# A change to a kernel

A Trainium2 kernel in Tile. Each change is traced through the code before it is run; then its result is given, and at the end why.

## The inputs

From the reference program:

~~~python
kernel_name = 'mk_pixart_seq_d1_seqx_r4_5fe24f'
~~~

The reference program's inputs, by name, type and shape:

~~~text
x: float32 [16, 256, 256]
cond_1024: float32 [16, 256]
ctx_1024: float32 [16, 256, 256]
L0_xcond_W_mod: float32 [256, 1536]
L0_xcond_b_mod: float32 [1536]
L0_xcond_W_qkv: float32 [256, 768]
L0_xcond_b_qkv: float32 [768]
L0_xcond_W_proj: float32 [256, 256]
L0_xcond_b_proj: float32 [256]
L0_xcond_W_qc: float32 [256, 256]
L0_xcond_b_qc: float32 [256]
L0_xcond_W_kvc: float32 [256, 512]
L0_xcond_b_kvc: float32 [512]
L0_xcond_W_cproj: float32 [256, 256]
L0_xcond_b_cproj: float32 [256]
L0_xcond_W_mlp1: float32 [256, 1024]
L0_xcond_b_mlp1: float32 [1024]
L0_xcond_W_mlp2: float32 [1024, 256]
L0_xcond_b_mlp2: float32 [256]
~~~

## The kernel

This version passes the check below. Parts that the changes do not touch are left out, as marked.

~~~python
from collections import defaultdict
from itertools import islice, zip_longest
from contextlib import ExitStack
import concourse.bass as bass
import concourse.tile as tile
from concourse import mybir
from concourse.masks import make_identity
from concourse._compat import with_exitstack
F32 = mybir.dt.float32
F32R = mybir.dt.float32r
AF = mybir.ActivationFunctionType
ALU = mybir.AluOpType
AX = mybir.AxisListType
P = 128
EPS = 1e-6
@with_exitstack
def pixart_block(
    ctx: ExitStack,
    tc: tile.TileContext,
    x, cond, ctxt,
    W_mod, b_mod, W_qkv, W_proj, b_proj, W_qc, W_kvc,
    W_cproj, b_cproj, W_mlp1, W_mlp2, b_mlp2, bias_rows,
    out,
):
    nc = tc.nc
    B, N, H = x.shape
    NH = 16
    HD = H // NH
    SCALE = HD ** -0.5
    NT = N // P
    KC = H // P
    MLP = W_mlp1.shape[1]
    NF = MLP // P
    class InOrder:
        def __init__(self, eng, on):
            self.eng, self.on = eng, on
        def __getattr__(self, op):
            f = getattr(self.eng, op)
            def issue(*a, **k):
                i = f(*a, **k)
                return tc.keep_in_program_order(i) if self.on else i
            return issue
    E_ = {'M': ((-17, -12, -10, -1, 1), (0, 3, 4, 7, 9), (8, 11, 13, 15)), 'CUT': 8, 'LN': {'s': 'pool', 'c': 'pool', 'q': 'pool'}, 'ON': (1, 1, 1), 'L0': -16, 'L1': 1, 'S0': -7, 'A0': 0, 'T0': 1, 'H': (7, 11, 14, 15), 'S1': 5, 'A1': 7, 'L2': 9, 'T1': 9, 'S2': 32, 'AP': 23, 'DV': (0, 1), 'HP': (1, 0), 'BZ': {}, 'AV': {1: [(1, 2), (1, 3)], 9: [(0, 0), (0, 1)]}, 'AHEAD': (0, 0, 0, 0, 0, 2), 'W1P': [(-9, 1), (-8, 1), (-7, 1), (-6, 1), (-5, 1), (-5, 5), (-4, 1), (-4, 3), (-4, 5), (-3, 1), (-3, 3), (-3, 5), (-2, 1)], 'W2P': [(-4, 7), (-3, 0), (-3, 4), (-3, 6), (-3, 7), (-2, 2), (-2, 4), (-2, 6), (-1, 0), (-1, 1)], 'XP': 1, 'IL': 1, 'MF': 0, 'SH': 4, 'RAMP': 1, 'HA': 1, 'MP': 16, 'W': (7, 1, 0, 0), 'PRE': 'z0qp z0kp load rest ld2 one0 silu b12 brow L0a turn L0b b4 L0d scale T0t sc1 hik lok L1a T0h L1b T0l b4 shift hiq K0a L1d bk loq K0m K0h K0x0 K0x1 K0y0p K0y1p T1t K0l T1h K0l0 K0l1 bq T1l Q0a Q0m Q0h Q0x0 Q0y0p Q0x1 Q0y1p Q0l Q0l0 Q0l1 z1kp z1qp K1a K1b hiv lov Q1a Q1b K1x0 K1x1 K1y0 K1y1 K1l K1l0 K1l1 Q1x0 Q1x1 Q1y0 Q1y1 Q1l Q1l0 Q1l1 L2a L2b L2c V0a V0b bv b5 ld3', 'SL': {(-1, 0): 'V1a', (-1, 1): 'T2t T2h T2p vone z2kp z2qp', (-1, 2): 'V1b', (-1, 3): 'rest', (-1,4): 'M0 rest one1 ld4', (-1, 5): 'K2a L3a', (-1, 6): 'K2m L3b L3p L3c', (-1, 7): 'd3 one2 rest', (0, 0): 'd6 rest', (0, 1): 'rest', (0, 2): 'd3', (0, 4): 'rest', (1, 0): 'rest', (1, 2): 'rest', (1, 4): 'rest', (30, 0): 'd3', (30, 1): 'd2', (30, 2): 'd3', (30, 5): 'd3', (31, 1): 'd2'}}
    PE = InOrder(nc.tensor, True)
    ACT, DVE, POOL, SP = (InOrder(e, True) for e in (nc.scalar, nc.vector, nc.gpsimd, nc.sync))
    const = ctx.enter_context(tc.tile_pool(name="const", bufs=1))
    work = ctx.enter_context(tc.tile_pool(name="work", bufs=2))
    dram = ctx.enter_context(tc.tile_pool(name="dram", bufs=2, space=bass.MemoryType.DRAM))
    psum = ctx.enter_context(tc.tile_pool(name="psum", bufs=2, space=bass.MemoryType.PSUM))
    LONG, SHORT = "gen", "tr"
    ps_turn = [0]
    def ps_gen(name, tag=None):
        if tag is None and ps_turn[0] is not None:
            ps_turn[0] ^= 1
            tag = (SHORT, LONG)[ps_turn[0]]
        tag = tag or SHORT
        return psum.tile([P, 512], F32, tag=tag, name=name, bufs=2)
    wz = const.tile([P, P], F32, name="wz")
    DVE.memset(wz, 0.0)
    ident = const.tile([P, P], F32, name="ident")
    make_identity(nc, ident)
    mhalf = const.tile([P, 2], F32, name="mhalf")
    POOL.memset(mhalf, -0.5)
    big = [const.tile([P, 2, 8, N], F32R, name=f"big{i}") for i in range(3)]
    vts = [const.tile([P, NT, NH, 32], F32, name=f"v{i}") for i in range(3)]
    wself = const.tile([P, 16, H], F32R, name="wself")
    ones = const.tile([8, N], F32, name="ones")
    DVE.memset(ones, 1.0)
    BMOD, BQKV, BQC, BKVC, BM1 = 0, 12, 18, 20, 24
    ct_ = work.tile([B, 2, H], F32, tag="qkh", name="c_sb", bufs=3)
    c_sb, th = ct_[:, 0], ct_[:, 1]
    SP.dma_start(c_sb, cond)
    X = {}
    def tok(ap, b):
        return ap[b].rearrange("(t p) h -> p t h", p=P)
    def load_x(b):
        X[b] = work.tile([P, NT, H], F32, tag="x", name=f"x_{b}", bufs=5)
        SP.dma_start(X[b], tok(x, b))
    brow = const.tile([32, P], F32, name="brow")
    def stage(w_ap, c0, name, tag="pt", bufs=5, t=None, q=SP):
        if t is None:
            t = work.tile([P, KC, H], F32, tag=tag, name=name, bufs=bufs)
        q.dma_start(t, w_ap[:, c0:c0 + H].rearrange("(k p) c -> p k c", p=P))
        return t
    def split(hi, lo, src, eng=POOL, hp=0):
        (DVE, POOL, ACT)[E_['HP'][hp]].tensor_copy(hi, src) if E_['HP'][hp] < 2 else ACT.copy(hi, src)
        eng.tensor_tensor(lo, src, hi, ALU.subtract)
    def wtile(name, c):
        return [const.tile([P, KC, c], F32R, name=f"{name}{s}") for s in ("h", "l")]
# ... lines 90 to 92 left out
    cpT = const.tile([P, 12, B], F32, name="cpT")
    bqkv = const.tile([P, 6, B], F32, name="bqkv")
    sc1 = const.tile([P, 2, 2, B], F32, name="sc1")
    bT = const.tile([P, 32], F32, name="bT")
    sT = const.tile([P, KC, B], F32, name="sT")
    cb = const.tile([P, H], F32, name="cb")
    gd = dram.tile([B, 4, H], F32, name="gd", bufs=1)
    cd = dram.tile([1, H], F32, name="cd", bufs=1)
    st = psum.tile([P, 2, 512], F32, tag="st", name="st", bufs=1)
    sp = psum.tile([P, 2, 512], F32, tag="s", name="s", bufs=1)
    spots = []
    def cols(dst, src, rhs, bias, name):
        pst = st[:, len(spots) % 2, 2 * B * len(spots):]
        spots.append(name)
        n = 0
        for w in src:
            for t in range(w.shape[2] // P):
                for k in range(KC):
                    PE.matmul(pst[:, n * B:(n + 1) * B], w[:, k, t * P:(t + 1) * P], rhs[:, k],
                              start=(k == 0), stop=(k == KC - 1))
                n += 1
        DVE.tensor_tensor(dst, pst[:, :n * B].rearrange("p (n b) -> p n b", b=B),
                          bias.unsqueeze(2).to_broadcast([P, n, B]), ALU.add)
    def cols_wide(dst, w, lhs, bias, name):
        row = work.tile([B, H], F32, tag="xg", name=f"row_{name}")
        pst = ps_gen(f"ps_{name}")
        for k in range(KC):
            PE.matmul(pst[:B, :H], lhs[:, k], w[:, k], start=(k == 0), stop=(k == KC - 1))
        ACT.copy(row, pst[:B, :H])
        yield
        pst = ps_gen(f"psc_{name}")
        for n in range(KC):
            PE.transpose(pst[:, n * B:(n + 1) * B], row[:, n * P:(n + 1) * P], ident[:B, :B])
        DVE.tensor_tensor(dst, pst[:, :KC * B].rearrange("p (n b) -> p n b", b=B),
                          bias.unsqueeze(2).to_broadcast([P, KC, B]), ALU.add)
    def busy(n, where):
        for _ in range(n):
            PE.matmul(where[:, :P], wz, wz, start=True, stop=True)
    ts = [work.tile([P, 2, KC, H], F32, tag="pt", name=f"wf{i}", bufs=5) for i in range(3)]
    wm0, wm1, wk, wq, wv = (ts[i // 2][:, i % 2] for i in range(5))
    dummy = const.tile([P, 2], F32, name="dummy")
    def f_load():
        X[0] = work.tile([P, NT, H], F32, tag="x", name="x_0", bufs=5)
        ACT.dma_start(X[0], tok(x, 0))
        stage(W_mod, H, "", t=wm1)
        SP.dma_start(brow, bias_rows)
        stage(W_qkv, H, "", t=wk)
        stage(W_mod, 0, "", t=wm0)
        stage(W_qkv, 0, "", t=wq)
        load_x(1)
        stage(W_qkv, 2 * H, "", t=wv)
    def f_silu():
        ACT.activation(dummy, mhalf, AF.Tanh)
        ACT.activation(th, c_sb, AF.Tanh, scale=0.5)
        DVE.scalar_tensor_tensor(th, th, 1.0, c_sb, ALU.add, ALU.mult)
    def f_turn():
        pst = st[:, 1, 480:]
        for k in range(KC):
            PE.transpose(pst[:, k * B:(k + 1) * B], th[:, k * P:(k + 1) * P], ident[:B, :B])
        ACT.mul(sT.rearrange("p k b -> p (k b)"), pst[:, :KC * B], 0.5)
    def f_brow():
        pst = sp[:, 1, :32]
        PE.transpose(pst[:, :32], brow, ident[:32, :32])
        ACT.copy(bT, pst[:, :32])
    def f_scale():
        cols(cpT[:, 2:4], [wm1], sT, bT[:, BMOD + 2:BMOD + 4], "scale")
    def f_sc1():
        DVE.tensor_scalar(sc1[:, 0], cpT[:, 2:4], 1.0, None, ALU.add)
    def f_shift():
        cols(cpT[:, 0:2], [wm0], sT, bT[:, BMOD:BMOD + 2], "shift")
    def f_b(i):
        w = (wq, wk, wv)[i]
        cols(bqkv[:, 2 * i:2 * i + 2], [w], cpT, bT[:, BQKV + 2 * i:BQKV + 2 * i + 2], "b" + "qkv"[i])
    def f_hi(i):
        ACT.copy((Wq, Wk, Wv)[i][0], (wq, wk, wv)[i])
    def f_lo(i):
        w = (Wq, Wk, Wv)[i]
        (POOL if i < 2 else DVE).tensor_tensor(w[1], (wq, wk, wv)[i], w[0], ALU.subtract)
    def setup_rest():
        gb = work.tile([B, 2, 2, H], F32, tag="pt", name="gb", bufs=5)
        gA, bb = gb[:, 0], gb[:, 1]
        bc = const.tile([1, H], F32, name="bc")
# ... lines 175 to 180 left out
        pst = ps_gen("ps_ga")
# ... lines 182 to 185 left out
        pst = ps_gen("ps_pb")
# ... lines 187 to 192 left out
        pst = ps_gen("ps_cb")
# ... lines 194 to 213 left out
    def layernorm(src, name):
        o = Box()
        def stats():
            o.st = work.tile([P, NT, 6], F32, tag="bnst", name=f"st_{name}")
            for t in range(NT):
                DVE.bn_stats(o.st[:, t], src()[:, t])
        def rstd(power=True):
            o.mv = work.tile([P, NT, 2], F32, tag="bnmv", name=f"mv_{name}")
            for t in range(NT):
                DVE.bn_aggr(o.mv[:, t], o.st[:, t])
            o.rs = work.tile([P, NT], F32, tag="rstd", name=f"rs_{name}")
            DVE.tensor_scalar(o.rs, o.mv[:, :, 1], EPS, None, ALU.add)
            if power:
                o.pow()
        def pow():
            POOL.tensor_tensor(o.rs, o.rs, mhalf, ALU.pow)
        def apply(eng=E_['LN'].get(name[0])):
            o.xn = work.tile([P, NT, H], F32, tag="xn", name=f"xn_{name}", bufs=3)
            if eng == "act":
                nb = work.tile([P, NT], F32, tag="nb", name=f"nb_{name}")
                DVE.scalar_tensor_tensor(nb, o.mv[:, :, 0], -1.0, o.rs, ALU.mult, ALU.mult)
            for t in range(NT):
                if eng == "act":
                    ACT.activation(o.xn[:, t], src()[:, t], AF.Identity, bias=nb[:, t:t + 1],
                                   scale=o.rs[:, t:t + 1])
                else:
                    (DVE if eng == "dve" else POOL).tensor_scalar(
                        o.xn[:, t], src()[:, t], o.mv[:, t, 0:1], o.rs[:, t:t + 1],
                        ALU.subtract, ALU.mult)
        o.steps, o.pow = [stats, rstd, apply], pow
        return o
    def transposed(src, name, scale=None, pool=False):
        o = Box()
        def turn():
            o.ps = ps_gen(f"psT_{name}", SHORT)
            for f in range(KC):
                for t in range(NT):
                    PE.transpose(o.ps[:, f * N + t * P:f * N + (t + 1) * P],
                                 src()[:, t, f * P:(f + 1) * P], ident)
        def high():
            hi = work.tile([P, KC, N], F32R, tag="xTh", name=f"xTh_{name}", bufs=5)
            lo = work.tile([P, KC, N], F32R, tag="xTl", name=f"xTl_{name}", bufs=5)
            o.xT = (hi, lo)
            if scale is None:
                ACT.copy(hi.rearrange("p k n -> p (k n)"), o.ps)
            else:
                for f in range(KC):
                    ACT.activation(hi[:, f], o.ps[:, f * N:(f + 1) * N], AF.Identity, scale=scale[f])
        def low():
            hi, lo = o.xT
            if scale is None:
                DVE.tensor_tensor(lo.rearrange("p k n -> p (k n)"), o.ps,
                                  hi.rearrange("p k n -> p (k n)"), ALU.subtract)
            else:
                for f in range(KC):
                    DVE.scalar_tensor_tensor(lo[:, f], o.ps[:, f * N:(f + 1) * N], scale[f],
                                             hi[:, f], ALU.mult, ALU.subtract)
        def low_pool():
            hi, lo = o.xT
            y = work.tile([P, KC, N], F32, tag="y", name=f"y_{name}", bufs=2)
            if scale is None:
                ACT.copy(y.rearrange("p k n -> p (k n)"), o.ps)
            else:
                for f in range(KC):
                    ACT.activation(y[:, f], o.ps[:, f * N:(f + 1) * N], AF.Identity, scale=scale[f])
            POOL.tensor_tensor(lo, y, hi, ALU.subtract)
        o.parts = [turn, high, low]
        o.low_pool = low_pool
        o.turn, o.high, o.low = turn, high, low_pool if pool else low
        return o
    def mm3(dst, W, f, xT):
        n = 0
        for k in range(KC):
            for a, b in ((W[0], xT[0]), (W[0], xT[1]), (W[1], xT[0])):
                PE.matmul(dst, a[:, k, f * P:(f + 1) * P], b[:, k],
                          start=(n == 0), stop=(n == 3 * KC - 1))
                n += 1
    def mm3_tok(dst, xT, t, W, kn=KC, start=True, stop=True):
        n = 0
        for k in range(kn):
            for a, b in ((xT[0], W[0]), (xT[0], W[1]), (xT[1], W[0])):
                PE.matmul(dst, a[:, k, t * P:(t + 1) * P], b[:, k],
                          start=(start and n == 0), stop=(stop and n == 3 * kn - 1))
                n += 1
    def lane(o, half):
        rows = slice(half * 64, half * 64 + 64)
        for low in (False, True):
            for f in range(2):
                for k in range(KC):
                    for a, b in (((1, 0),) if low else ((0, 0), (0, 1))):
                        xT, W = o.src.xT, o.W
                        x_, w_ = xT[a][rows, k], W[b][rows, k]
                        if o.tok:
                            x_ = x_[:, f * P:(f + 1) * P]
                        else:
                            w_ = w_[:, f * P:(f + 1) * P]
                        PE.matmul(o.ps[:, f * N:(f + 1) * N], *((x_, w_) if o.tok else (w_, x_)),
                                  start=o.fresh, stop=(half == 1 and low and k == KC - 1),
                                  skip_group_check=True)
                        o.fresh = False
                        yield
    def lanes(x, y):
        if x:
            x.ps, x.fresh = ps_gen(f"ps_{x.name}", LONG), True
        return zip_longest(*(lane(o, half) for half, o in enumerate((x, y)) if o))
    def run(steps, n=12):
        for _ in islice(steps, n):
            pass
    def to_stack(W, src, bias, dst, which, name):
        o = Box()
        lo_row = (2, 1)[which]
        o.W, o.src, o.tok, o.name = W, src, False, name
        def first():
            o.ps = ps_gen(f"ps_{name}", LONG)
            mm3(o.ps[:, 0:N], W, 0, src.xT)
        def third():
            mm3(o.ps[:, N:], W, 1, src.xT)
        def second():
            third()
            high()
        def high():
            o.hi = work.tile([P, KC, N], F32R, tag="qkh", name=f"h_{name}", bufs=3)
            for f in range(KC):
                ACT.activation(o.hi[:, f], o.ps[:, f * N:(f + 1) * N], AF.Identity, bias=bias[f])
        def low():
            o.lo = work.tile([P, KC, N], F32R, tag="qkl", name=f"l_{name}", bufs=3)
            for f in range(KC):
                DVE.scalar_tensor_tensor(o.lo[:, f], o.ps[:, f * N:(f + 1) * N], bias[f], o.hi[:, f],
                                         ALU.add, ALU.subtract)
        def low_pool():
            o.lo = work.tile([P, KC, N], F32R, tag="qkl", name=f"l_{name}", bufs=3)
            y = work.tile([P, KC, N], F32, tag="A", name=f"y_{name}", bufs=1)
            for f in range(KC):
                ACT.activation(y[:, f], o.ps[:, f * N:(f + 1) * N], AF.Identity, bias=bias[f])
            POOL.tensor_tensor(o.lo, y, o.hi, ALU.subtract)
        def send(f, part, q=SP):
            row = f * 64 + ((0, 3 - lo_row)[part] if part < 2 else lo_row)
            q.dma_start(dst[row:row + 4 * HD - 3:4].bitcast(F32), (o.hi if part < 2 else o.lo)[:, f].bitcast(F32))
        def send_all():
            for part in range(3):
                for f in range(KC):
                    send(f, part)
        o.send = send
        o.parts = [first, second, low]
        o.third = third
        o.low_pool = low_pool
        o.high, o.low = high, low
        o.send_high = lambda: [send(f, part) for part in range(2) for f in range(KC)]
        o.send_low = lambda: [send(f, 2) for f in range(KC)]
        o.steps = [first, second, lambda: (low(), send_all())]
        return o
    def to_v(W, src, vt, name):
        o = Box()
        o.W, o.src, o.tok, o.name = W, src, True, f"v_{name}"
        def first():
            o.ps = ps_gen(f"psv_{name}", SHORT)
            mm3_tok(o.ps[:, 0:H], src.xT, 0, W)
        def second():
            mm3_tok(o.ps[:, H:], src.xT, 1, W)
            keep()
        def keep():
            ACT.copy(vt[:, :, :, 0:HD], o.ps.rearrange("p (t h i) -> p t h i", t=NT, h=NH))
        o.steps = [first, second]
        o.keep = keep
        return o
    X1 = {}
    G = {}
    X2d = dram.tile([B, N, H], F32, name="x2d", bufs=1)
    def load(u):
        if u.kind == "s":
            load_x(u.b)
        else:
            u.ct = work.tile([P, NT, H], F32, tag="c", name=f"c_{u.b}")
            SP.dma_start(u.ct, tok(ctxt, u.b))
    def bc_t(ap):
        return ap.unsqueeze(1).to_broadcast([P, NT, H])
    def build_pre(u):
        b = u.b
        u.mx = None
        if u.kind == "s":
            ln = layernorm(lambda: X[b], f"s{b}")
            u.ln = [ln]
            T = transposed(lambda: ln.xn, f"s{b}", [sc1[:, 0, f, b:b + 1] for f in range(KC)])
            u.T = [T]
            u.K = to_stack(Wk, T, [bqkv[:, 2 + f, b:b + 1] for f in range(KC)], u.k, 1, f"k{b}")
            u.Q = to_stack(Wq, T, [bqkv[:, f, b:b + 1] for f in range(KC)], u.q, 0, f"q{b}")
            u.V = to_v(Wv, T, u.v, f"s{b}")
        else:
            lc = layernorm(lambda: u.ct, f"c{b}")
            lx = layernorm(lambda: X1[b], f"q{b}")
            u.ln = [lc, lx]
            Tc = transposed(lambda: lc.xn, f"c{b}", pool=True)
            Tx = transposed(lambda: lx.xn, f"q{b}", pool=True)
            u.T = [Tc, Tx]
            u.K = to_stack(Wkc, Tc, [bT[:, BKVC + f:BKVC + f + 1] for f in range(KC)], u.k, 1, f"kc{b}")
            u.Q = to_stack(Wqc, Tx, [bT[:, BQC + f:BQC + f + 1] for f in range(KC)], u.q, 0, f"qc{b}")
            u.V = to_v(Wvc, Tc, u.v, f"c{b}")
    def build_post(u):
        b, name = u.b, f"{u.kind}{u.b}"
        W = Wp if u.kind == "s" else Wcp
        o = Box()
        def begin():
            if u.kind == "c":
                return
            G[b] = work.tile([P, 2, H], F32, tag="g", name=f"g_{b}", bufs=3)
            SP.dma_start(G[b].rearrange("p a h -> p (a h)"),
                         gd[b, 0:2].rearrange("a h -> (a h)").partition_broadcast(P))
        def gate():
            if u.kind == "c":
                return
            o.xg = work.tile([P, NT, H], F32, tag="xg", name=f"xg_{b}")
            POOL.tensor_tensor(o.xg, X[b], bc_t(G[b][:, 1]), ALU.add)
        def turn(hf):
            o.ps = ps_gen(f"psA{hf}_{name}", SHORT)
            for t in range(NT):
                for r in range(2):
                    PE.transpose(o.ps[:, (2 * t + r) * P:(2 * t + r + 1) * P],
                                 u.oT[hf][:, r, t * P:(t + 1) * P], ident)
        def norm(hf):
            if hf == 0:
                o.A = work.tile([P, NT, H], F32, tag="A", name=f"A_{name}", bufs=1)
            pv = o.ps.rearrange("p (x h c) -> p x h c", x=4, h=4)
            rc = work.tile([P, 4, 4, 1], F32, tag="rc", name=f"rc{hf}_{name}")
            DVE.reciprocal(rc, pv[:, :, :, HD:HD + 1])
            A = o.A.rearrange("p t (r f) -> p (t r) f", r=2)[:, :, 64 * hf:64 * hf + 64]
            DVE.tensor_tensor(A.rearrange("p x (h i) -> p x h i", h=4),
                              pv[:, :, :, 0:HD], rc.to_broadcast([P, 4, 4, HD]), ALU.mult)
        aT = transposed(lambda: o.A, f"a{name}", pool=True)
        def proj(half):
            if half == 0:
                o.ps = ps_gen(f"psP_{name}")
            for t in range(NT):
                for k in range(KC):
                    for a, b in (((1, 0),) if half else ((0, 0), (0, 1))):
                        PE.matmul(o.ps[:, t * H:(t + 1) * H], aT.xT[a][:, k, t * P:(t + 1) * P], W[b][:, k],
                                  start=(half == t == k == b == 0), stop=(half == 1 and t == NT - 1 and k == KC - 1),
                                  skip_group_check=True)
        def end():
            t1 = work.tile([P, NT, H], F32, tag="t1", name=f"t1_{name}")
            o.t1 = t1
            ACT.copy(t1.rearrange("p t h -> p (t h)"), o.ps)
        def add():
            t1 = o.t1
            if u.kind == "s":
                POOL.tensor_tensor(t1, t1, bc_t(G[b][:, 0]), ALU.mult)
                X1[b] = work.tile([P, NT, H], F32, tag="x1", name=f"x1_{b}", bufs=5)
                POOL.tensor_tensor(X1[b], o.xg, t1, ALU.add)
            else:
                POOL.tensor_tensor(t1, t1, X1[b], ALU.add)
                o.out = t1
        def store():
            if u.kind == "c":
                SP.dma_start(tok(X2d, b), o.out)
        o.W, o.src, o.tok, o.name = W, aT, True, f"P_{name}"
        o.aT, o.begin, o.gate, o.turn, o.norm, o.proj, o.end, o.add, o.store = aT, begin, gate, turn, norm, proj, end, add, store
        u.post = o
        o.hurry = u.kind == "s" and b in (0, B - 1)
    def heads(g):
        return [(par, 2 * g + j) for j in range(2) for par in range(2)]
    turn_of_s = [0]
    def s_tile(u, g, par, t, bank=None, home=sp):
        alone = bank is None
        if alone:
            turn_of_s[0] ^= 1
            bank = turn_of_s[0]
        apart = isinstance(home, tuple)
        for j in range(2):
            PE.matmul((home[bank] if apart else home[:, bank])[:, j * N:(j + 1) * N],
                      u.q[par * 64:par * 64 + 63, 2 * g + j, t * P:(t + 1) * P],
                      u.k[par * 64:par * 64 + 63, 2 * g + j, :], start=True, stop=True)
            if j == 0:
                yield
        if u.mx is None:
            u.mx = work.tile([P, 2, 2, 4, NT], F32, tag="mx", name=f"mx_{u.n}", bufs=3)
        mx = u.mx.rearrange("p f r a t -> p r f a t")
        a = slice(2 * (g % 2), 2 * (g % 2) + 2)
        if alone or apart:
            src = home[bank] if apart else sp[:, bank]
            DVE.tensor_reduce(mx[:, par, g // 2, a, t], src.rearrange("p (j n) -> p j n", j=2),
                              AX.X, ALU.max)
        elif bank == 1:
            DVE.tensor_reduce(mx[:, :, g // 2, a, t], home.rearrange("p r (j n) -> p r j n", j=2),
                              AX.X, ALU.max)
        yield
    def m_part(u, hf):
        pst = ps_gen(f"psm_{u.n}_{hf}", SHORT)
        PE.transpose(pst[:16, :P], u.mx[:, hf].rearrange("p r a t -> p (r a t)"), ident)
        m = work.tile([16, P], F32R, tag="m", name=f"m_{u.n}_{hf}", bufs=1)
        ACT.mul(m, pst[:16, :P], -1.0)
        for par in range(2):
            SP.dma_start(u.q[par * 64 + 63:par * 64 + 64, 4 * hf:4 * hf + 4, :].bitcast(F32),
                         m[par * 8:(par + 1) * 8].bitcast(F32))
    def t_part(u, pair, par, st):
        for c in range(NT):
            PE.matmul(st[:, par, c * N:(c + 1) * N],
                      u.k[par * 64:par * 64 + 64, pair, c * P:(c + 1) * P],
                      u.q[par * 64:par * 64 + 64, pair, :], start=True, stop=True)
            if c == 0:
                yield
        yield
    def exp(u, pair, st):
        u.pt[pair] = work.tile([P, 2, NT, N], F32, tag="pt", name=f"pt_{u.n}_{pair}", bufs=5)
        ACT.activation(u.pt[pair].rearrange("p r c n -> p (r c n)"), st.rearrange("p r n -> p (r n)"),
                       AF.Exp, scale=SCALE)
    later = []
    def exps():
        for f in later:
            f()
        later.clear()
    def in_turn(*pieces):
        for _ in range(2):
            for f in pieces:
                next(f)
    def av_part(u, g):
        if g % 2 == 0:
            u.po = ps_gen(f"o_{u.n}_{g}", SHORT).rearrange("p (g n) -> p g n", g=2)
        for c in range(NT):
            for h in range(4):
                par, pair = g % 2, g // 2 * 4 + h
                PE.matmul(u.po[h * 32:(h + 1) * 32, g % 2], u.v[:, c, par * 8 + pair], u.pt[pair][:, par, c],
                          start=(c == 0), stop=(c == NT - 1), tile_position=(0, h * 32))
        if g % 2 == 1:
            oT = work.tile([P, 2, N], F32, tag="oT", name=f"oT_{u.n}_{g}")
            last = u.n == nu - 1 and g == 3
            (DVE.tensor_copy if last else ACT.copy)(oT.rearrange("p g n -> p (g n)"),
                                                    u.po.rearrange("p g n -> p (g n)"))
            u.oT.append(oT)
# ... lines 541 to 546 left out
    for n, (kind, b) in enumerate(seq):
        u = Box()
        u.n, u.kind, u.b = n, kind, b
        u.qk, u.v = big[n % 3], vts[n % 3]
        u.q, u.k = u.qk[:, 0], u.qk[:, 1]
        u.oT, u.pt = [], {}
        units.append(u)
    nu = len(units)
    M = {}
    def mlp_load(b):
        m = M[b] = Box()
        m.h, m.hT = {}, {}
        m.xt = work.tile([P, NT, H], F32, tag="x", name=f"x2_{b}", bufs=5)
        SP.dma_start(m.xt, tok(X2d, b))
        m.ln = layernorm(lambda: m.xt, f"m{b}")
    def mlp_bias(b):
        POOL.tensor_tensor(M[b].xt, M[b].xt, bc_t(cb), ALU.add)
    def mlp_stats(b):
        M[b].ln.steps[0]()
        M[b].ln.steps[1]()
    def mlp_apply(b):
        M[b].ln.steps[2]("dve")
    def mlp_residual(b):
        m = M[b]
        m.g = work.tile([P, 2, H], F32, tag="g", name=f"gm_{b}", bufs=3)
        SP.dma_start(m.g.rearrange("p a h -> p (a h)"),
                     gd[b, 2:4].rearrange("a h -> (a h)").partition_broadcast(P))
        m.xg = work.tile([P, NT, H], F32, tag="xg", name=f"xmg_{b}")
        DVE.tensor_tensor(m.xg, m.xt, bc_t(m.g[:, 1]), ALU.add)
    def mlp_T(b):
        m = M[b]
        pst = ps_gen(f"psT_m{b}", SHORT)
# ... lines 579 to 582 left out
        y = work.tile([P, KC, N], F32, tag="y", name=f"xTf_m{b}", bufs=2)
        hi, lo = (Wkc, Wqc)[b % 2]
# ... lines 585 to 594 left out
        m.xT = (hi, lo)
    NCH = NF // 2
    def mlp_first(b, c, park=None):
        ph = ps_gen(f"ph_{b}_{c}", LONG).rearrange("p (j n) -> p j n", j=2)
        for j in range(2):
            mm3(ph[:, j], W1, 2 * c + j, M[b].xT)
        if park is not None:
            kept = work.tile([P, 2, N], F32, tag=park[0], name=f"hk_{b}_{c}", bufs=park[1])
            for j in range(2):
                f = BM1 + 2 * c + j
                DVE.tensor_scalar(kept[:, j], ph[:, j], bT[:, f:f + 1], None, ALU.add)
            ph = kept
        M[b].h[c] = ph
    def mlp_gelu(b, c):
        ph = M[b].h.pop(c)
        hf = work.tile([P, 2, N], F32, tag="pt", name=f"hf_{b}_{c}", bufs=5)
        hh = work.tile([P, 2, N], F32R, tag="qkh", name=f"hh_{b}_{c}", bufs=3)
        hl = work.tile([P, 2, N], F32R, tag="qkl", name=f"hl_{b}_{c}", bufs=3)
# ... lines 613 to 621 left out
    def mlp_second(b, c):
# ... lines 623 to 629 left out
        if c == NCH - 1:
            t1 = work.tile([P, NT, H], F32, tag="t1", name=f"mt_{b}")
            for t in range(NT):
                DVE.tensor_tensor(t1[:, t], m.po[t], m.g[:, 0], ALU.mult)
            y = work.tile([P, NT, H], F32, tag="x1", name=f"y_{b}", bufs=5)
# ... lines 635 to 639 left out
    def mlp_w1():
# ... lines 641 to 651 left out
        mod = (x for p in parts for x in (p, p))
        def cut(j):
            c = slice(j * H, (j + 1) * H)
            split(W1[0][:, :, c], W1[1][:, :, c], wf[j], hp=1)
# ... lines 656 to 673 left out
    def mlp_w2():
        wf = []
        for j in range(4):
            wf.append(work.tile([P, 2, H], F32, tag="x", name=f"w2_{j}", bufs=5))
# ... lines 678 to 680 left out
        gB, bb = [work.tile([B, 2, H], F32, tag="c", name=n) for n in ("gB", "bb2")]
# ... lines 682 to 687 left out
        pst = ps_gen("ps_gm")
# ... lines 689 to 696 left out
    at = defaultdict(list)
    w1, w2, rest = mlp_w1(), mlp_w2(), setup_rest()
    u0, u1 = units[:2]
    def one_rows(i):
        for par in range(2):
            SP.dma_start(big[i][par * 64 + 63:par * 64 + 64, 1].bitcast(F32), ones)
# ... lines 703 to 748 left out
    word["M0"] = lambda: m_part(u0, 0)
    word["rest"] = lambda: next(rest, None)
    word["vone"] = lambda: [POOL.memset(v[:, :, :, HD:], 1.0) for v in vts]
    for n, f in (("load", f_load), ("silu", f_silu), ("turn", f_turn), ("brow", f_brow),
                 ("scale", f_scale), ("sc1", f_sc1), ("shift", f_shift)):
        word[n] = f
    for i in range(3):
        for n, f in (("b", f_b), ("hi", f_hi), ("lo", f_lo)):
            word[n + "qkv"[i]] = lambda f=f, i=i: f(i)
    for w in E_['PRE'].split():
        word[w]()
    for p, ws in E_['SL'].items():
        at[p] += [word[w] for w in ws.split()]
    ACT.on, POOL.on, SP.on = E_['ON']
    at_end = defaultdict(list)
    def end(p, f, *a):
        at_end[p // 16 - 1, p % 16].append(lambda: f(*a))
    for b, ps in enumerate(E_['M']):
        for p, f in zip(ps, (mlp_load, mlp_bias, mlp_stats, mlp_apply, mlp_T)):
            end(p, f, b)
    for c, p in enumerate(E_['H']):
        end(p, mlp_first, 0, c, (("c", 2), ("x1", 5))[c // 2])
    def unit(n):
        return units[n] if 0 <= n < nu else None
    def visit(n, k, home=sp):
        v, e = unit(n + 1), k
        s = []
        if v:
            s = [s_tile(v, e // 2, par, e % 2, par, home) for par in range(2)]
        if n < 0:
            in_turn(*s)
            return
        bank = sp if n == nu - 1 and k % 2 else st
        t = [t_part(units[n], k, par, bank) for par in range(2)]
        in_turn(*s)
        in_turn(*t)
        later.append(lambda: exp(units[n], k, bank))
    def beat(n, k):
        if n < 0:
            visit(n, k, (st, sp)[k % 2])
            return
        cur, prev, nxt = unit(n), unit(n - 1), unit(n + 1)
        q2, q3, q4 = (v if v and v.n >= m else None
                      for v, m in zip(map(unit, (n + 2, n + 3, n + 4)), (1, 2, 3)))
        p1, p2, p3 = (v and v.post for v in map(unit, (n - 1, n - 2, n - 3)))
        whole = n > nu - 4
        if n - 2 > nu - 5:
            p2 = None
        if n - 3 > nu - 5 or p3 and p3.hurry:
            p3 = None
        q3T = q3
        lc = q4 if q4 and q4.kind == "c" else None
        ls = q4 if q4 and q4.kind == "s" else None
        lx = q3 if q3 and q3.kind == "c" else None
        late = lx and lx.b in (0, 1, B - 2, B - 1)
        early = lc if lc and lc.b not in (0, 1, B - 2, B - 1) else None
        if k == 0 and q2:
            q2.K.high()
            q2.K.send_high()
        if k == 2 and p2:
            p2.end()
        if k == 4 and q2:
            q2.Q.high()
            q2.Q.send_high()
        if k == 6 and q2:
            q2.V.keep()
        light = k == 6 and nxt and 3 < n < nu - 4 and not lx
        home = sp
        if light:
            home = sp[:, 0], ps_gen("s1", SHORT)
        elif nxt and n * 8 + k >= nu * 8 - 17 and k % 2:
            home = ps_gen("s0", LONG), ps_gen("s1", LONG)
        visit(n, k, home)
        if k == 0:
            if cur:
                m_part(cur, 1)
            exps()
            if prev:
                av_part(prev, 2)
                av_part(prev, 3)
            if q2:
                q2.K.low()
                q2.K.send_low()
            if p3:
                p3.add()
            if ls and n > 0:
                load(ls)
            if lc:
                lc.ln[0].steps[0]()
            if p1:
                p1.gate()
        elif k == 1:
            exps()
            run(lanes(q2 and q2.Q, p2))
            if lc:
                lc.ln[0].steps[1]()
                lc.ln[0].steps[2]()
        elif k == 2:
            exps()
            if prev:
                p1.turn(1)
            if q3T:
                q3T.T[0].turn()
                q3T.T[0].high()
            if prev:
                p1.norm(1)
            if p2 and p2.hurry:
                p2.add()
        elif k == 3:
            exps()
            if q3T and q3T.kind == "s":
                q3T.T[0].low()
            run(lanes(q2 and q2.V, q2 and q2.Q))
            if q3T and q3T.kind == "c":
                q3T.T[0].low()
        elif k == 4:
            if nxt:
                m_part(nxt, 0)
            exps()
            if cur:
                av_part(cur, 0)
                av_part(cur, 1)
            if prev:
                p1.aT.turn()
                p1.aT.high()
            if q2:
                q2.Q.low()
                q2.Q.send_low()
            if p3:
                p3.store()
            if late:
                for f in lx.ln[1].steps:
                    f()
            if ls and not late:
                ls.ln[0].steps[0]()
                ls.ln[0].steps[1](False)
        elif k == 5:
            exps()
            run(lanes(q3 and q3.K, q2 and q2.V))
            if prev:
                p1.aT.low()
            if ls and late:
                for f in ls.ln[0].steps:
                    f()
            elif ls:
                ls.ln[0].pow()
                ls.ln[0].steps[2]()
            if early:
                early.ln[1].steps[0]()
            v = unit(n + 5)
            if v and v.kind == "c":
                load(v)
        elif k == 6:
            exps()
            if cur:
                cur.post.begin()
                cur.post.turn(0)
            if lx:
                lx.T[1].turn()
                lx.T[1].high()
            if early:
                early.ln[1].steps[1]()
                early.ln[1].steps[2]()
            if prev and whole:
                p1.proj(0)
                p1.proj(1)
        elif k == 7:
            exps()
            run(lanes(None if whole else p1, q3 and q3.K))
            if prev and whole:
                p1.end()
                p1.add()
                p1.store()
            if cur:
                cur.post.norm(0)
            if lx:
                lx.T[1].low()
    ps_turn[0] = None
    for n in range(-1, nu):
        ACT.on = E_['ON'][0] or n >= nu - 1
        for k in range(8):
            beat(n, k)
            for f in at[n, k]:
                f()
            if (n - nu, k) in W1P:
                next(w1, None)
            if (n - nu, k) in W2P:
                next(w2, None)
            for q in (2 * k, 2 * k + 1):
                for f in at_end[n - nu, q]:
                    f()
    last = units[-1]
    av_part(last, 2)
    av_part(last, 3)
    o = last.post
    pst = iter([lambda: o.turn(1), lambda: o.norm(1),
                lambda: (o.aT.turn(), o.aT.high()), o.aT.low,
                lambda: o.proj(0), lambda: o.proj(1), lambda: (o.end(), o.add(), o.store())])
    chunks = [(b, c) for b in range(B) for c in range(NCH)]
# ... lines 948 to 953 left out
        ACT.on = i < E_['AP']
# ... lines 955 to 962 left out
        for _, f in zip(range(1), pst):
# ... lines 964 to 973 left out
_P = 'L0_xcond_'
_INS = ['x', 'cond_1024', 'ctx_1024'] + [_P + n for n in (
    'W_mod', 'b_mod', 'W_qkv', 'W_proj', 'b_proj', 'W_qc', 'W_kvc',
    'W_cproj', 'b_cproj', 'W_mlp1', 'W_mlp2', 'b_mlp2')] + ['bias_rows']
_OUTS = [((16, 256, 256), 'float32')]
def _layout(inputs):
    import numpy as _np
    def heads_inner(a):
        s = a.shape
        return a.reshape(s[:-1] + (s[-1] // 128, 8, 16)).swapaxes(-1, -2).reshape(s)
# ... lines 984 to 991 left out
def kernel(**inputs):
# ... lines 993 to 999 left out
    for name, a in _layout(inputs).items():
        arrays[f"in_{name}_dram"] = a
        args.append(nc.dram_tensor(f"in_{name}_dram", a.shape, _mybir.dt.from_np(a.dtype), kind="ExternalInput").ap())
    for i, (shape, dtype) in enumerate(_OUTS):
        dt = _mybir.dt.from_np(_np.dtype(dtype))
        args.append(nc.dram_tensor(f"out_{i}_dram", shape, dt, kind="ExternalOutput").ap())
# ... lines 1006 to 1010 left out
~~~

## The check

Each version is built for the chip and then run in the instruction-level simulator with its race detector on. The run must end, and the outputs must be finite and agree with the reference within bounds. A version can fail by a data race, a semaphore race, a deadlock, NaN or inf, wrong values, a read of memory that it has not written, or a refusal by the build. The simulator fills memory that was never written with NaN and refuses most reads of bytes that still belong to an earlier tile. Tile gives a tile its slot at its first write; tiles of one tag take their slots in the order in which the code first writes them, while other ready work may be reordered; a deadlock over slots is found when the kernel is built. The race detector takes semaphore waits and drains, with what follows from them, as order. Queue order serves between TensorE's matmuls and transposes, except in the row-tile case below; on another engine it does not order a compute instruction's write after an earlier compute instruction's read, whatever the distance. It also counts as data races, when nothing orders them, two engines on one PSUM bank and 32-partition quadrant, reads included; two matmuls from different row tiles of one tiling mode into one bank and quadrant; and two Pool instructions in which different Q7 cores both read or both write the same 16 partitions, the cores being counted from each operand's start partition. A wait on an engine's compute instruction covers its earlier compute instructions. Most reads of SBUF or PSUM bytes last written under another tensor's name are refused, padding included.

## Change 1, to the kernel above

~~~diff
--- before.py
+++ after.py
@@ -1,5 +1,5 @@
 from collections import defaultdict
-from itertools import islice, zip_longest
+from itertools import chain, zip_longest
 from contextlib import ExitStack
 import concourse.bass as bass
 import concourse.tile as tile
@@ -63,6 +63,9 @@
     POOL.memset(mhalf, -0.5)
     big = [const.tile([P, 2, 8, N], F32R, name=f"big{i}") for i in range(3)]
     vts = [const.tile([P, NT, NH, 32], F32, name=f"v{i}") for i in range(3)]
+    mxs = [const.tile([P, 160], F32, name=f"mx{i}") for i in range(3)]
+    for t_ in mxs:
+        POOL.memset(t_, 0.0)
     wself = const.tile([P, 16, H], F32R, name="wself")
     ones = const.tile([8, N], F32, name="ones")
     DVE.memset(ones, 1.0)
@@ -242,14 +245,47 @@
                         ALU.subtract, ALU.mult)
         o.steps, o.pow = [stats, rstd, apply], pow
         return o
+    def whole(pieces, o):
+        for i, p in enumerate(pieces):
+            PE.transpose(o.ps[:, i * P:(i + 1) * P], p, ident)
+    def after(name):
+        gate = PE.nop()
+        tc.add_manual_dep(gate.ins, name, mybir.DependencyInfo(
+            mybir.DependencyClass.Sync, mybir.DependencyReason.DATA), reason="one bank, two halves of the array")
+    def half_turns(pieces, o):
+        done = []
+        def half(h):
+            rows = slice(64 * h, 64 * h + 64)
+            for i, p in enumerate(pieces):
+                if i == 0 and done:
+                    after(done[0])
+                ins = PE.transpose(o.ps[:, i * P + 64 * h:i * P + 64 * h + 64], p[rows], ident[rows, rows])
+                if i == len(pieces) - 1:
+                    done.append(ins.ins.name)
+                yield
+        return half(0), half(1)
     def transposed(src, name, scale=None, pool=False):
         o = Box()
+        def pieces():
+            o.ps = ps_gen(f"psT_{name}", SHORT)
+            return [src()[:, t, f * P:(f + 1) * P] for f in range(KC) for t in range(NT)]
         def turn():
-            o.ps = ps_gen(f"psT_{name}", SHORT)
-            for f in range(KC):
-                for t in range(NT):
-                    PE.transpose(o.ps[:, f * N + t * P:f * N + (t + 1) * P],
-                                 src()[:, t, f * P:(f + 1) * P], ident)
+            whole(pieces(), o)
+        def halves():
+            return half_turns(pieces(), o)
+        def evac():
+            y = o.y = work.tile([P, KC, N], F32, tag="y", name=f"y_{name}", bufs=2)
+            if scale is None:
+                ACT.copy(y.rearrange("p k n -> p (k n)"), o.ps)
+            else:
+                for f in range(KC):
+                    ACT.activation(y[:, f], o.ps[:, f * N:(f + 1) * N], AF.Identity, scale=scale[f])
+        def cut():
+            hi = work.tile([P, KC, N], F32R, tag="xTh", name=f"xTh_{name}", bufs=5)
+            lo = work.tile([P, KC, N], F32R, tag="xTl", name=f"xTl_{name}", bufs=5)
+            o.xT = (hi, lo)
+            POOL.tensor_copy(hi, o.y)
+            POOL.tensor_tensor(lo, o.y, hi, ALU.subtract)
         def high():
             hi = work.tile([P, KC, N], F32R, tag="xTh", name=f"xTh_{name}", bufs=5)
             lo = work.tile([P, KC, N], F32R, tag="xTl", name=f"xTl_{name}", bufs=5)
@@ -280,6 +316,7 @@
         o.parts = [turn, high, low]
         o.low_pool = low_pool
         o.turn, o.high, o.low = turn, high, low_pool if pool else low
+        o.halves, o.evac, o.cut = halves, evac, cut
         return o
     def mm3(dst, W, f, xT):
         n = 0
@@ -297,6 +334,8 @@
                 n += 1
     def lane(o, half):
         rows = slice(half * 64, half * 64 + 64)
+        if half:
+            after(o.seen)
         for low in (False, True):
             for f in range(2):
                 for k in range(KC):
@@ -307,17 +346,24 @@
                             x_ = x_[:, f * P:(f + 1) * P]
                         else:
                             w_ = w_[:, f * P:(f + 1) * P]
-                        PE.matmul(o.ps[:, f * N:(f + 1) * N], *((x_, w_) if o.tok else (w_, x_)),
-                                  start=o.fresh, stop=(half == 1 and low and k == KC - 1),
-                                  skip_group_check=True)
+                        ins = PE.matmul(o.ps[:, f * N:(f + 1) * N], *((x_, w_) if o.tok else (w_, x_)),
+                                        start=o.fresh, stop=(half == 1 and low and k == KC - 1),
+                                        skip_group_check=True)
+                        o.seen = ins.ins.name
                         o.fresh = False
                         yield
-    def lanes(x, y):
+    def lane0(x):
         if x:
             x.ps, x.fresh = ps_gen(f"ps_{x.name}", LONG), True
-        return zip_longest(*(lane(o, half) for half, o in enumerate((x, y)) if o))
-    def run(steps, n=12):
-        for _ in islice(steps, n):
+        return lane(x, 0) if x else iter(())
+    def lane1(y):
+        return lane(y, 1) if y else iter(())
+    def take(it, n):
+        for _ in range(n):
+            next(it, None)
+            yield
+    def beside(a, b):
+        for _ in zip_longest(chain(*a), chain(*b)):
             pass
     def to_stack(W, src, bias, dst, which, name):
         o = Box()
@@ -389,7 +435,7 @@
         return ap.unsqueeze(1).to_broadcast([P, NT, H])
     def build_pre(u):
         b = u.b
-        u.mx = None
+        u.mx = mxs[u.n % 3]
         if u.kind == "s":
             ln = layernorm(lambda: X[b], f"s{b}")
             u.ln = [ln]
@@ -423,12 +469,13 @@
                 return
             o.xg = work.tile([P, NT, H], F32, tag="xg", name=f"xg_{b}")
             POOL.tensor_tensor(o.xg, X[b], bc_t(G[b][:, 1]), ALU.add)
+        def pieces(hf):
+            o.ps = ps_gen(f"psA{hf}_{name}", SHORT)
+            return [u.oT[hf][:, r, t * P:(t + 1) * P] for t in range(NT) for r in range(2)]
         def turn(hf):
-            o.ps = ps_gen(f"psA{hf}_{name}", SHORT)
-            for t in range(NT):
-                for r in range(2):
-                    PE.transpose(o.ps[:, (2 * t + r) * P:(2 * t + r + 1) * P],
-                                 u.oT[hf][:, r, t * P:(t + 1) * P], ident)
+            whole(pieces(hf), o)
+        def halves(hf):
+            return half_turns(pieces(hf), o)
         def norm(hf):
             if hf == 0:
                 o.A = work.tile([P, NT, H], F32, tag="A", name=f"A_{name}", bufs=1)
@@ -466,7 +513,7 @@
                 SP.dma_start(tok(X2d, b), o.out)
         o.W, o.src, o.tok, o.name = W, aT, True, f"P_{name}"
         o.aT, o.begin, o.gate, o.turn, o.norm, o.proj, o.end, o.add, o.store = aT, begin, gate, turn, norm, proj, end, add, store
-        u.post = o
+        u.post, o.halves = o, halves
         o.hurry = u.kind == "s" and b in (0, B - 1)
     def heads(g):
         return [(par, 2 * g + j) for j in range(2) for par in range(2)]
@@ -483,26 +530,31 @@
                       u.k[par * 64:par * 64 + 63, 2 * g + j, :], start=True, stop=True)
             if j == 0:
                 yield
-        if u.mx is None:
-            u.mx = work.tile([P, 2, 2, 4, NT], F32, tag="mx", name=f"mx_{u.n}", bufs=3)
-        mx = u.mx.rearrange("p f r a t -> p r f a t")
+        mx = u.mx[:, 128 * (g // 2):128 * (g // 2) + 16].rearrange("p (r a t) -> p r a t", r=2, a=4)
         a = slice(2 * (g % 2), 2 * (g % 2) + 2)
         if alone or apart:
             src = home[bank] if apart else sp[:, bank]
-            DVE.tensor_reduce(mx[:, par, g // 2, a, t], src.rearrange("p (j n) -> p j n", j=2),
+            DVE.tensor_reduce(mx[:, par, a, t], src.rearrange("p (j n) -> p j n", j=2),
                               AX.X, ALU.max)
         elif bank == 1:
-            DVE.tensor_reduce(mx[:, :, g // 2, a, t], home.rearrange("p r (j n) -> p r j n", j=2),
+            DVE.tensor_reduce(mx[:, :, a, t], home.rearrange("p r (j n) -> p r j n", j=2),
                               AX.X, ALU.max)
         yield
     def m_part(u, hf):
-        pst = ps_gen(f"psm_{u.n}_{hf}", SHORT)
-        PE.transpose(pst[:16, :P], u.mx[:, hf].rearrange("p r a t -> p (r a t)"), ident)
-        m = work.tile([16, P], F32R, tag="m", name=f"m_{u.n}_{hf}", bufs=1)
-        ACT.mul(m, pst[:16, :P], -1.0)
+        u.pm = ps_gen(f"psm_{u.n}_{hf}", SHORT)
+        PE.transpose(u.pm[:, :P], u.mx[:, 32 * hf:32 * hf + P], ident)
+        m_send(u, hf)
+    def m_halves(u, hf):
+        o = Box()
+        o.ps = u.pm = ps_gen(f"psm_{u.n}_{hf}", SHORT)
+        return half_turns([u.mx[:, 32 * hf:32 * hf + P]], o)
+    def m_send(u, hf):
+        m = work.tile([P, P], F32R, tag="m", name=f"m_{u.n}_{hf}", bufs=1)
+        at = 96 * hf
+        ACT.mul(m[at:at + 16], u.pm[at:at + 16, :P], -1.0)
         for par in range(2):
             SP.dma_start(u.q[par * 64 + 63:par * 64 + 64, 4 * hf:4 * hf + 4, :].bitcast(F32),
-                         m[par * 8:(par + 1) * 8].bitcast(F32))
+                         m[at + par * 8:at + (par + 1) * 8].bitcast(F32))
     def t_part(u, pair, par, st):
         for c in range(NT):
             PE.matmul(st[:, par, c * N:(c + 1) * N],
@@ -783,7 +835,10 @@
         in_turn(*s)
         in_turn(*t)
         later.append(lambda: exp(units[n], k, bank))
+    none = (), ()
+    rest_x = rest_y = ()
     def beat(n, k):
+        nonlocal rest_x, rest_y
         if n < 0:
             visit(n, k, (st, sp)[k % 2])
             return
@@ -791,12 +846,11 @@
         q2, q3, q4 = (v if v and v.n >= m else None
                       for v, m in zip(map(unit, (n + 2, n + 3, n + 4)), (1, 2, 3)))
         p1, p2, p3 = (v and v.post for v in map(unit, (n - 1, n - 2, n - 3)))
-        whole = n > nu - 4
+        apart = n > nu - 4
         if n - 2 > nu - 5:
             p2 = None
         if n - 3 > nu - 5 or p3 and p3.hurry:
             p3 = None
-        q3T = q3
         lc = q4 if q4 and q4.kind == "c" else None
         ls = q4 if q4 and q4.kind == "s" else None
         lx = q3 if q3 and q3.kind == "c" else None
@@ -819,10 +873,8 @@
         elif nxt and n * 8 + k >= nu * 8 - 17 and k % 2:
             home = ps_gen("s0", LONG), ps_gen("s1", LONG)
         visit(n, k, home)
+        exps()
         if k == 0:
-            if cur:
-                m_part(cur, 1)
-            exps()
             if prev:
                 av_part(prev, 2)
                 av_part(prev, 3)
@@ -838,39 +890,33 @@
             if p1:
                 p1.gate()
         elif k == 1:
-            exps()
-            run(lanes(q2 and q2.Q, p2))
+            m = m_halves(cur, 1) if cur else none
+            x, y = lane0(q2 and q2.Q), lane1(p2)
+            beside([m[0], x], [take(y, 4), m[1], y])
+            if cur:
+                m_send(cur, 1)
             if lc:
                 lc.ln[0].steps[1]()
                 lc.ln[0].steps[2]()
         elif k == 2:
-            exps()
-            if prev:
-                p1.turn(1)
-            if q3T:
-                q3T.T[0].turn()
-                q3T.T[0].high()
-            if prev:
-                p1.norm(1)
+            T = q3.T[0].halves() if q3 else none
+            A = p1.halves(1) if prev else none
+            x, y = lane0(q2 and q2.V), lane1(q2 and q2.Q)
+            beside([T[0], A[0], take(x, 2)], [take(y, 10)])
+            rest_x, rest_y = [x], [T[1], A[1], y]
             if p2 and p2.hurry:
                 p2.add()
         elif k == 3:
-            exps()
-            if q3T and q3T.kind == "s":
-                q3T.T[0].low()
-            run(lanes(q2 and q2.V, q2 and q2.Q))
-            if q3T and q3T.kind == "c":
-                q3T.T[0].low()
+            beside(rest_x, rest_y)
+            if q3:
+                q3.T[0].evac()
+                q3.T[0].cut()
+            if prev:
+                p1.norm(1)
         elif k == 4:
-            if nxt:
-                m_part(nxt, 0)
-            exps()
             if cur:
                 av_part(cur, 0)
                 av_part(cur, 1)
-            if prev:
-                p1.aT.turn()
-                p1.aT.high()
             if q2:
                 q2.Q.low()
                 q2.Q.send_low()
@@ -883,10 +929,15 @@
                 ls.ln[0].steps[0]()
                 ls.ln[0].steps[1](False)
         elif k == 5:
-            exps()
-            run(lanes(q3 and q3.K, q2 and q2.V))
+            m = m_halves(nxt, 0) if nxt else none
+            aT = p1.aT.halves() if prev else none
+            x, y = lane0(q3 and q3.K), lane1(q2 and q2.V)
+            beside([m[0], take(x, 7), aT[0], x], [take(y, 2), aT[1], m[1], y])
+            if nxt:
+                m_send(nxt, 0)
             if prev:
-                p1.aT.low()
+                p1.aT.evac()
+                p1.aT.cut()
             if ls and late:
                 for f in ls.ln[0].steps:
                     f()
@@ -899,30 +950,30 @@
             if v and v.kind == "c":
                 load(v)
         elif k == 6:
-            exps()
             if cur:
                 cur.post.begin()
-                cur.post.turn(0)
-            if lx:
-                lx.T[1].turn()
-                lx.T[1].high()
+            T = lx.T[1].halves() if lx else none
+            A = cur.post.halves(0) if cur else none
+            y = lane1(q3 and q3.K)
+            beside([T[0], A[0]], [take(y, 8 if lx else 4)])
+            rest_y = [T[1], A[1], y]
             if early:
                 early.ln[1].steps[1]()
                 early.ln[1].steps[2]()
-            if prev and whole:
+            if prev and apart:
                 p1.proj(0)
                 p1.proj(1)
         elif k == 7:
-            exps()
-            run(lanes(None if whole else p1, q3 and q3.K))
-            if prev and whole:
+            beside([lane0(None if apart else p1)], rest_y)
+            if lx:
+                lx.T[1].evac()
+                lx.T[1].cut()
+            if prev and apart:
                 p1.end()
                 p1.add()
                 p1.store()
             if cur:
                 cur.post.norm(0)
-            if lx:
-                lx.T[1].low()
     ps_turn[0] = None
     for n in range(-1, nu):
         ACT.on = E_['ON'][0] or n >= nu - 1
~~~

### Trace

1. The hunks in order.
- Imports: `islice` out, `chain` in.
- `mxs`: three const tiles [128,160] fp32, zeroed by Pool.
- `whole`, `after`, `half_turns`: transposes split into array rows 0:64 and 64:128 into one PSUM bank, with a PE nop that waits. `evac` and `cut` use tags `y`, `xTh`, `xTl`.
- `lane` gains `after(o.seen)`; `lanes` and `run` give way to `lane0`, `lane1`, `take`, `beside`.
- `u.mx = mxs[u.n % 3]`.
- Post `pieces` and `halves`, SHORT tag.
- `s_tile`, `m_part`, `m_halves`, `m_send`: new mx columns, `m` is [128,128], `at = 96 * hf`.
- `beat`: local `whole` renamed `apart`; new schedule for k = 0..7; `exps()` hoisted.

2. Is the mx layout consistent? g = 0,1 write columns 0:16 and g = 2,3 write 128:144, in (r a t) order.
- hf = 0 transposes columns 0:128, so the maxima land on partitions 0:16 and `at` = 0.
- hf = 1 transposes 32:160; column 128 lands on partition 128 − 32 = 96 = `at`.
- The other columns are written by `POOL.memset(t_, 0.0)` under the same name.
- `ACT.mul(m[96:112], ...)` starts on a quadrant boundary. The DMAs read m[96:104] and m[104:112], both just written.

Timing: unit n+1 gets g = 0,1 at k = 0..3 and is read at k = 5. It gets g = 2,3 at k = 4..7 and is read at k = 1 of the next round, before `t_part` for pair 4 at k = 4. Layout and timing agree.

3. Do half transposes fill the tile? `p[rows]` is [64,128], `ident[rows, rows]` is [64,64], both starting at partition 64h. The output is [128,64] at column i·128 + 64h. With N = 256, KC = 2, NT = 2, piece i = 2f + t sits at i·128 = f·N + t·P, the old offset. For psA, i = 2t + r, also as before. Four pieces times two halves cover all 512 columns. Nothing accumulates in these banks, so one half clearing written-bits loses no sum.

4. Can two row tiles hit one bank unordered? The Trainium skill, "PSUM — Partial Sum Buffer", states that different row tiles may not access one bank at the same time and that software must synchronise them. The guard is `if i == 0 and done: after(done[0])`, which acts only if the other half has already finished.
- k = 1: m[0] is step 1 and appends to `done` before its yield; m[1] is step 5. Gated.
- k = 2/3: T[0] is steps 1-4 and A[0] steps 5-8; T[1] and A[1] run at k = 3. Gated.
- k = 5: aT[1] is steps 3-6, m[1] step 7 after m[0] at step 1, aT[0] steps 9-12, waiting on the last aT[1]. In the last round `nxt` is absent, `take(x, 7)` still yields 7 times, and aT[0] starts at step 8 > 6. Gated.
- k = 6/7: half 0 at k = 6, half 1 at k = 7. Gated.

The same page warns that an increment on a trailing nop is no completion signal. Here the nop is the waiter and the awaited name is the transpose or matmul itself. The check counts a wait, with what follows from it, as order, and a wait on the last piece covers the earlier ones.

5. Is `o.seen` the last half-0 matmul when half 1 starts? The generator reads it at its first step.
- Q: all 12 at k = 1, half 1 from k = 2.
- V: 2 at k = 2 and 10 at k = 3, half 1 at k = 5.
- K: 7 + 5 at k = 5, half 1 at k = 6 and 7.
- Projection: half 0 at k = 7 when n ≤ nu−4, half 1 at k = 1 of the next round when n−2 ≤ nu−5, the same set of units.

Each trailing `x` or `y` in the chains drains its 12 matmuls, so no term is dropped. The x and y lanes always target different LONG tiles.

6. Does the lazily read `o.ps` change under a generator? `cur.post.ps` is set at k = 6 and used through `norm(0)` at k = 7; `lane0(p1)` and `proj` set another unit's box. `p1.ps` is set at k = 2 and used through `norm(1)` at k = 3, while `p2.end()` reads a different box. No overwrite occurs in between.

7. LONG, two slots. V now opens at k = 2, after `p2.end()` at the head of k = 2 frees a slot; Q holds the other until `Q.low()` at k = 4. K opens at k = 5, `V.keep()` at k = 6 frees a slot for the projection at k = 7, and K is freed at k = 0. The s0/s1 pair begins at n = nu−3, k = 7, where q3 is absent, `apart` holds and V was kept at k = 6. At most two are live.

8. SHORT, two slots, with PE in program order.
- k = 0: po. k = 1: m. k = 4: po. Each is read within its beat.
- k = 5: m and aT, freed by `m_send` and `evac` before `s1` at k = 6.
- k = 6 to 7: T and A, or A and psP when `apart` (q3 absent, so no T). Both stay held to k = 7, where `evac`, `end` and `norm(0)` free them, and `beat` opens no third.
- k = 2 to 3: T and A now both stay held, where A used to be freed within k = 2.

A third SHORT write between beats 2 and 3 would deadlock. Work placed there: (0,2) `d3` with `prev` absent, (30,2) `d3` and W2P (−2,2) with q3 absent, each leaving one slot. At (1,2) `rest` runs with both held. Whether that step of `setup_rest` opens a PSUM tile is in lines left out.

9. SBUF tags.
- `y` (2): each `evac` is followed at once by `cut`.
- `A` (1): written at k = 7 and k = 3, read at k = 5, next allocated at k = 7.
- `oT` (2): live k = 4..7 and k = 0..3.
- `xn` (3): at k = 6, q4's context tile, lx's tile and `early` make 3.
- `xTh`/`xTl` (5) are first written in no earlier beat than before, and their last readers come in no later beat.

`cut` runs on Pool with SBUF operands only, all from partition 0, so no Q7 cores cross. Growth is 1920 − 384 = 1536 bytes per partition; the total cannot be formed because lines 90 to 92 are left out.

10. Removed names. No printed line still calls `lanes`, `run` or `islice`, and `whole` is no longer shadowed in `beat`. Hoisting `exps()` drops no wait, since it follows the same `visit`. The lines left out may use other names and are not judged.

11. Weighing. No printed line yields a certain fault. The riskiest new access is the second half transpose into the bank the first half wrote, closed by `after(done[0])`; for the lanes it is closed by `after(o.seen)`. The open risks rest on unseen lines or the builder: a SHORT slot at (1,2), the handling of the nop's wait, and SBUF space. The forecast is that the version passes.

Verdict before the run: it passes the check (chance of passing: 57 in 100).

### Result

The version passed the check. It also gave the right result on a Trainium2 chip.

## Why change 1 passed

A near version failed with a data race:

~~~text
PsumBankConflict: PSUM bank conflict (core 0): PE WRITE(ps_k3_718) and the earlier PE WRITE(ps_k3_718) both use PSUM bank 7, partitions 0-31, and nothing orders them: the earlier instruction is PE instruction #327 and engine PE is only synchronized with PE instructions through #304. PSUM collision: two Tensor Engine matmuls from different row tiles (stationary operands at SBUF partitions 0 and 64, tiling mode 64x128) write the same PSUM bank quadrant (partitions 0-127 and 0-127) without ordering. The PE array runs different row tiles of one tiling mode concurrently; on trn2 this is NRT error 1004 (PSUM_COLLISION) at 4 or more fp32 columns per matmul and silently wrong sums at 1-2 columns.
[cut]
~~~

From that version to this one (the hunks that bear on the fault; 11 others are left out):

~~~diff
--- before.py
+++ after.py
@@ -333,4 +335,6 @@
     def lane(o, half):
         rows = slice(half * 64, half * 64 + 64)
+        if half:
+            after(o.seen)
         for low in (False, True):
             for f in range(2):
@@ -343,7 +347,8 @@
                         else:
                             w_ = w_[:, f * P:(f + 1) * P]
-                        PE.matmul(o.ps[:, f * N:(f + 1) * N], *((x_, w_) if o.tok else (w_, x_)),
-                                  start=o.fresh, stop=(half == 1 and low and k == KC - 1),
-                                  skip_group_check=True)
+                        ins = PE.matmul(o.ps[:, f * N:(f + 1) * N], *((x_, w_) if o.tok else (w_, x_)),
+                                        start=o.fresh, stop=(half == 1 and low and k == KC - 1),
+                                        skip_group_check=True)
+                        o.seen = ins.ins.name
                         o.fresh = False
                         yield
@@ -945,6 +930,13 @@
                 ls.ln[0].steps[1](False)
         elif k == 5:
-            exps()
-            run(lanes(q3 and q3.K, q2 and q2.V))
+            m = m_halves(nxt, 0) if nxt else none
+            aT = p1.aT.halves() if prev else none
+            x, y = lane0(q3 and q3.K), lane1(q2 and q2.V)
+            beside([m[0], take(x, 7), aT[0], x], [take(y, 2), aT[1], m[1], y])
+            if nxt:
+                m_send(nxt, 0)
+            if prev:
+                p1.aT.evac()
+                p1.aT.cut()
             if ls and late:
                 for f in ls.ln[0].steps:
@@ -959,32 +951,23 @@
                 load(v)
         elif k == 6:
-            exps()
             if cur:
                 cur.post.begin()
-            if cur and lx:
-                a, t = cur.post.halves(0), lx.T[1].halves()
-                run(zip_longest(chain(a[0], t[0]), chain(t[1], a[1])))
-            elif cur and q3 and not whole:
-                turning = cur.post.halves(0)
-                lower = lane1(q3.K)
-                run(zip_longest(turning[0], islice(lower, 4)))
-            elif cur:
-                cur.post.turn(0)
-            if lx:
-                lx.T[1].evac()
+            T = lx.T[1].halves() if lx else none
+            A = cur.post.halves(0) if cur else none
+            y = lane1(q3 and q3.K)
+            beside([T[0], A[0]], [take(y, 8 if lx else 4)])
+            rest_y = [T[1], A[1], y]
             if early:
                 early.ln[1].steps[1]()
                 early.ln[1].steps[2]()
-            if prev and whole:
+            if prev and apart:
                 p1.proj(0)
                 p1.proj(1)
         elif k == 7:
-            exps()
-            x = lane0(None if whole else p1)
-            if cur and q3 and not lx and not whole:
-                run(zip_longest(x, chain(turning[1], lower)))
-            else:
-                run(zip_longest(x, lane1(q3 and q3.K)))
-            if prev and whole:
+            beside([lane0(None if apart else p1)], rest_y)
+            if lx:
+                lx.T[1].evac()
+                lx.T[1].cut()
+            if prev and apart:
                 p1.end()
                 p1.add()
~~~

The weak place is `lane`, where two row tiles add into one LONG PSUM tile. `lane0` uses operand rows 0:64 and `lane1` rows 64:128, and both write `o.ps[:, f * N:(f + 1) * N]` on all 128 partitions.

The deciding rule comes from the message, and the Trainium skill, "PSUM — Partial Sum Buffer", agrees: matmuls from different row tiles of one tiling mode must not use one bank and quadrant unordered, and queue order is not enough.

The near version has no gate in `lane`. At k = 6 it runs `lower = lane1(q3.K)` with `islice(lower, 4)` after K's half 0 in `run(lanes(q3 and q3.K, q2 and q2.V))` at k = 5. The message names `ps_k3_718`, stationary operands at partitions 0 and 64, and TensorE synchronized only through #304 while the earlier write is #327. The exact pair is likely a k = 5 matmul and a k = 6 one.

This version keeps K's half 1 at k = 6 but adds `if half: after(o.seen)`: a nop waits on the twelfth half-0 matmul (7 + 5 at k = 5), which covers the earlier eleven.

The original kernel also had no gate. There K's half 1 came at k = 7, likely ordered by waits met at k = 7 in `visit`, before the lanes (not run).

The trace in hindsight. The forecast was right. Steps 4 and 5 decided it: they found the row-tile rule and showed `after(o.seen)` waiting on the last half-0 matmul for Q, V, K and the projection, the very gate the near version lacks.

Step 8 rested on left-out lines for `rest` at (1,2), step 9 for the SBUF total, step 10 for removed names, and step 4 on the builder honouring the nop's wait. The pass settles the SHORT slot, the space, the names and the detector's acceptance of the nop; the chip run gave the right result.

To carry over. When a change reschedules matmuls or transposes of one tiling mode that use rows 0:64 and 64:128 of the array into one PSUM bank and quadrant, check that a wait, with what follows from it, or an explicit drain orders the first instruction of the later half after the last instruction of the earlier half, and that an awaited name is already the last one when the wait is traced.
